# A change to a kernel

A Trainium2 kernel in Tile for eight cores. Each change is traced through the code before it is run; then its result is given, and at the end why.

## The inputs

From the reference program:

~~~python
kernel_name = 'mk_adj_preln_d4_adj_r2_6950bc'
~~~

The reference program's inputs, by name, type and shape, before any split over the cores:

~~~text
x: bfloat16 [3327, 64]
adj: bfloat16 [3327, 3327]
L0_gnn_W: bfloat16 [128, 64]
L0_gnn_b: bfloat16 [64]
L1_gnn_t: bfloat16 [1]
L1_gnn_B: bfloat16 [64, 64]
L1_gnn_W1: bfloat16 [65, 128]
L1_gnn_b1: bfloat16 [128]
L1_gnn_W2: bfloat16 [128, 64]
L1_gnn_b2: bfloat16 [64]
L2_gnn_weight: bfloat16 [64, 64]
L2_gnn_bias: bfloat16 [64]
L3_gnn_weight: bfloat16 [64, 64]
L3_gnn_bias: bfloat16 [64]
~~~

## The kernel

This version passes the check below. Parts that the changes do not touch are left out, as marked.

~~~python
import math
from contextlib import nullcontext
from concourse import mybir
import concourse.bass as bass
AF = mybir.ActivationFunctionType
ALU = mybir.AluOpType
AX = mybir.AxisListType
BF = mybir.dt.bfloat16
F32 = mybir.dt.float32
I16 = mybir.dt.int16
N = 3327
D = 64
R = 416
NT = 26
HOLE = 2912
EPS = 1e-5
TWO_T = 2.0 * math.atanh(1.0 - 1e-5)
BIG = float(2 ** 32)
KG = 72
TB = (2, 3, 0, 1)
def input_shard_spec():
    return {}
def kernel(tc, ins, outs):
# ... lines 24 to 27 left out
    with (
        tc.tile_pool(name="const", bufs=1) as cp,
        tc.tile_pool(name="keep", bufs=1) as kp,
        tc.tile_pool(name="work", bufs=2) as wp,
        tc.tile_pool(name="small", bufs=1) as sp,
        tc.tile_pool(name="psb", bufs=2, space=bass.MemoryType.PSUM) as pbig,
        tc.tile_pool(name="ps1", bufs=2, space=bass.MemoryType.PSUM) as pone,
        tc.tile_pool(name="pss", bufs=1, space=bass.MemoryType.PSUM) as psm,
    ):
        def big(dt=F32):
            w = 512 if dt == F32 else 1024
            return pbig.tile([128, 2, w], dt, name="big" + ("f" if dt == F32 else "h"), tag="big")
        def one():
            return pone.tile([128, 512], F32, name="one", tag="one")
        def acc():
            return [psm.tile([128, 512], F32, name="acc%d" % b, tag="acc%d" % b) for b in range(2)]
        def sm(shape, name, dt=F32):
            return sp.tile(shape, dt, name=name)
        pid = nc.sync.partition_id()
        row0 = nc.s_assert_within(pid * R - ((pid + 1) >> 3), 0, N - R,
                                  skip_runtime_bounds_check_because="pid is 0..7: the start is 416 pid, and 2911 for 7")
        row0 = nc.sync.snap(row0)
        piv = nc.vector.partition_id()
# ... lines 51 to 53 left out
        xloc = kp.tile([128, 4, D], BF, name="xloc")
        nc.sync.dma_start(out=xloc[:, 0:3, :], in_=x[bass.ds(row0, 384), :].rearrange("(t p) c -> p t c", p=128))
        nc.sync.dma_start(out=xloc[:, 3, :], in_=x[bass.ds(row0 + 384, 32), :].unsqueeze(0).to_broadcast([4, 32, 64]))
        slab = kp.tile([128, 4, 3328], BF, name="slab", tag="slab")
# ... lines 58 to 69 left out
        def load(name, src, shape, eng, keep=False):
            t = cp.tile(shape, BF, name=name)
            i = eng.dma_start(out=t[:], in_=src)
            if keep:
                tc.keep_in_program_order(i)
            return t
        W0 = ins["L0_gnn_W"]
        wab = cp.tile([64, 129], BF, name="wab")
# ... lines 78 to 87 left out
        w2 = load("w2", ins["L1_gnn_W2"][:, :], [128, 64], early)
        ident = cp.tile([128, 128], BF, name="ident")
        nc.gpsimd.memset(ident[:], 0.0)
        nc.gpsimd.affine_select(out=ident[:], in_=ident[:], compare_op=ALU.not_equal, fill=1.0, base=0,
                                pattern=[[-1, 128]], channel_multiplier=1)
        zt = cp.tile([128, 512], BF, name="zt")
        nc.vector.memset(zt[:], 0.0)
        epst = cp.tile([128, 1], F32, name="epst")
        nc.vector.memset(epst[:], EPS)
        sel = cp.tile([128, 4], BF, name="sel")
        nc.gpsimd.memset(sel[:], 1.0)
        nc.gpsimd.affine_select(out=sel[:], in_=sel[:], compare_op=ALU.is_ge, fill=0.0, base=0,
                                pattern=[[-32, 4]], channel_multiplier=1)
        nc.gpsimd.affine_select(out=sel[:], in_=sel[:], compare_op=ALU.is_ge, fill=0.0, base=31,
                                pattern=[[32, 4]], channel_multiplier=-1)
        blk = cp.tile([128, 1], F32, name="blk")
        nc.vector.tensor_copy(blk[:], sel[:, bass.ds(kb, 1)])
        h0 = kp.tile([128, 4, 66], BF, name="h0")
# ... lines 106 to 108 left out
        blk4 = cp.tile([128, 4], F32, name="blk4")
        nc.vector.memset(blk4[:], 1.0)
        nc.vector.tensor_copy(blk4[:, 3:4], blk[:])
        id4 = cp.tile([128, 32], BF, name="id4")
# ... lines 113 to 115 left out
        phalf = cp.tile([128, 4], F32, name="phalf")
        nc.gpsimd.memset(phalf[:], 0.5)
        wb65 = cp.tile([65, 65], F32, name="wb65")
        nc.gpsimd.memset(wb65[:], 0.0)
        nc.gpsimd.memset(wb65[64:65, 64:65], 1.0)
        nc.gpsimd.tensor_copy(wb65[0:64, 0:64], wab[:, 64:128])
        def warm(n, lhsT, rhs, ps):
            m, w = lhsT.shape[-1], rhs.shape[-1]
            for _ in range(n):
                nc.tensor.matmul(ps[0][0:m, 0:w], lhsT, rhs, start=True, stop=True)
        def bc(ap, n):
            return ap.unsqueeze(2).to_broadcast([128, n, D])
        def bt4(ap):
            return ap.unsqueeze(1).to_broadcast([128, 4, D])
        def own(T, t):
            if isinstance(T, list):
                return T[t // 2][:, 128 * (t % 2):128 * (t % 2) + 128]
            return T[:, 128 * t:128 * t + 128]
        def rep4(ap, K):
            return ap.unsqueeze(1).to_broadcast([K, 4, 32])
        def quad(ap):
            return ap.rearrange("c (k i) -> c k i", k=4)
        def sumsq(xc, ss, tag, split=(0, 1)):
            for t in TB:
                j = sp.tile([128, D], F32, name="junk%s%d" % (tag, t), tag="junk%d" % t)
                if t in split:
                    nc.vector.scalar_tensor_tensor(j[:], xc[:, t, :], 1.0, xc[:, t, :], ALU.mult, ALU.mult,
                                                   accum_out=ss[:, t:t + 1])
                else:
                    nc.scalar.activation(j[:], xc[:, t, :], AF.Square, accum_out=ss[:, t:t + 1])
        def rstd(xc, tag, split=(0, 1)):
            ss = sm([128, 4], "ss" + tag)
            sumsq(xc, ss, tag, split)
            rs = sm([128, 4], "rs" + tag)
            nc.scalar.activation(rs[:], ss[:], AF.Abs_reciprocal_sqrt, bias=epst[:], scale=1.0 / D)
            return rs
        def relu_scale(h, xc, rs):
            for t in TB:
                if t == 2:
                    nc.scalar.activation(h[:, t, :], xc[:, t, :], AF.Relu, scale=rs[:, t:t + 1])
                else:
                    nc.vector.tensor_scalar(h[:, t, :], xc[:, t, :], 0.0, rs[:, t:t + 1], ALU.max, ALU.mult)
        def mask_last(xc):
            nc.vector.tensor_scalar(xc[:, 3, :], xc[:, 3, :], blk[:, 0:1], None, ALU.mult)
        def transpose_own(h, K, f32=False):
            ps = [one(), one()]
            for t in range(3):
                o = (t % 2) * 128
                nc.tensor.matmul(ps[t // 2][0:K, o:o + 128], h[:, t, 0:K], (identf if f32 else ident)[:],
                                 start=True, stop=True)
            nc.tensor.matmul(ps[1][0:K, 128:160], h[:, 3, 0:K], (id4f if f32 else id4)[:], start=True, stop=True)
            return ps
        def evac_T(hT, ps, K, a, b):
            a(hT[:, 0:256], ps[0][0:K, 0:256])
            b(hT[:, 256:384], ps[1][0:K, 0:128])
            b(quad(hT[:, 384:512]), rep4(ps[1][0:K, 128:160], K))
        def gather(dst, src):
            with tc.collective(replica_groups=groups, shared_outs=[dst], sems=1) as cc:
                (recv,) = cc.sems
                cc.remote_dma_broadcast_einops(dst, src, remote_sem=recv, repeat="R p f -> S p R f")
                cc.wait_inc(recv, 16, acquire=[dst])
        def tcols(SG, K, j):
            if j < 24:
                return SG[0:K, j // 3, 128 * (j % 3):128 * (j % 3) + 128]
            return SGp[0:K, j - 24, :]
        def packed(g, K, name, eng):
            pk = kp.tile([128, 2, K], BF, name=name)
            s = [g[:, k:8:4, 3, 0:K] for k in range(4)]
            eng.tensor_tensor(pk[:], s[0], s[1], ALU.add)
            eng.tensor_tensor(pk[:], pk[:], s[2], ALU.add)
            eng.tensor_tensor(pk[:], pk[:], s[3], ALU.add)
            return pk
        def feat(g, pk, K, j):
            return g[:, j // 3, j % 3, 0:K] if j < 24 else pk[:, j - 24, 0:K]
        HALVES = ((0, 256), (256, R))
        def agg_mm(ps, M, lhsT, rhs, start, stop):
            for b, (lo, hi) in enumerate(HALVES):
                i = nc.tensor.matmul(ps[b][0:M, 0:hi - lo], lhsT, rhs[:, lo:hi], start=start, stop=stop)
            return i
        def evac_agg(ps, M, tag):
            aT = [sp.tile([M, 256], F32, name="aT%s%d" % (tag, b), tag="aT%d" % b) for b in range(2)]
            nc.scalar.copy(aT[0][:], ps[0][0:M, 0:256])
            nc.vector.tensor_copy(aT[1][:, 0:128], ps[1][0:M, 0:128])
            nc.vector.tensor_copy(quad(aT[1][:, 128:256]), rep4(ps[1][0:M, 128:160], M))
            return aT
        def aggregate(g, pk, wT, M):
            ps = acc()
            for j in range(NT):
                i = agg_mm(ps, M, feat(g, pk, M, j), wT[:, j, :], j == 0, j == NT - 1)
            return ps, i
        nc.scalar.preload_act_table(AF.Abs_reciprocal_sqrt)
        warm(10, ident[:], zt[:], acc())
        x0 = kp.tile([128, 4, D], F32, name="x0")
        nc.gpsimd.tensor_copy(x0[:], xloc[:])
        s = sm([128, 4], "s0")
        nc.vector.tensor_reduce(s[:], xloc[:], axis=AX.X, op=ALU.add)
        nm = sm([128, 4], "nm0")
        nc.vector.tensor_scalar(nm[:], s[:], -1.0 / D, None, ALU.mult)
        x0c = kp.tile([128, 4, D], F32, name="x0c")
        nc.vector.tensor_tensor(x0c[:], xloc[:], bc(nm[:], 4), ALU.add)
# ... lines 216 to 225 left out
        wl2 = load("wl2", ins["L2_gnn_weight"][:, :], [64, 64], nc.sync, True)
        bl2 = load("bl2", ins["L2_gnn_bias"][:].partition_broadcast(128), [128, 64], nc.sync, True)
        wl3 = load("wl3", ins["L3_gnn_weight"][:, :], [64, 64], nc.sync, True)
        bl3 = load("bl3", ins["L3_gnn_bias"][:].partition_broadcast(128), [128, 64], nc.sync, True)
        g0 = kp.tile([128, 8, 4, 66], BF, name="g0")
        gather(g0[:].rearrange("p r t c -> p r (t c)"), h0[:].rearrange("p t c -> p (t c)"))
        ps = transpose_own(h0, 64)
        hT0 = kp.tile([64, 512], BF, name="hT0")
        evac_T(hT0, ps, 64, nc.scalar.copy, nc.vector.tensor_copy)
        ps = big()
        for t in range(4):
            nc.tensor.matmul(ps[:, 0, t * 64:(t + 1) * 64], own(hT0[:], t), wab[:, 0:64], start=True, stop=True)
        A0 = kp.tile([128, 4, D], F32, name="A0")
# ... lines 239 to 241 left out
        btb = cp.tile([64, 64], BF, name="btb")
        nc.vector.tensor_copy(btb[:], bt_ps[0:64, 0, 0:64])
        btf = cp.tile([64, 64], F32, name="btf")
        nc.vector.tensor_copy(btf[:], btb[:])
        bts = cp.tile([64, 1], F32, name="bts")
        nc.vector.tensor_reduce(bts[:], btf[:], axis=AX.X, op=ALU.add)
        nc.vector.tensor_scalar(bts[:], bts[:], -1.0 / D, None, ALU.mult)
        btc = cp.tile([64, 64], F32, name="btc")
        nc.vector.tensor_scalar(btc[:], btf[:], bts[:, 0:1], None, ALU.add)
        pk0 = packed(g0, 65, "pk0", nc.gpsimd)
        spk = kp.tile([128, 2, 4, 128], BF, name="spk")
        for q in range(2):
            for t in range(4):
                nc.gpsimd.tensor_copy(quad(spk[:, q, t, :]),
                                      slab[:, t, :].rearrange("p (r s) -> p r s", s=R)[:, 4 * q:4 * q + 4, 384:416])
        adjT = kp.tile([128, NT, R], BF, name="adjT")
        aps = acc()
        agg_mm(aps, 65, h0[:, 0, 0:65], zt, True, False)
        for t in range(4):
            o = (t % 2) * 128
            nc.tensor.matmul(aps[t // 2][0:65, o:o + (128 if t < 3 else 32)], h0[:, t, 0:65],
                             (ident if t < 3 else id4)[:], start=False, stop=False)
        def adj_T(out_ps, j):
            for t in range(4):
                if j < 24:
                    c0 = R * (j // 3) + 128 * (j % 3)
                    src = slab[:, t, c0:c0 + 128]
                else:
                    src = spk[:, j - 24, t, :]
                w = 128 if t < 3 else 32
                nc.tensor.matmul(out_ps[:, 128 * t:128 * t + w], src, ident[:, 0:w], is_transpose=True,
                                 start=True, stop=True)
        k = 0
        for g in range(0, NT, 2):
# ... lines 276 to 279 left out
            else:
                ps = pone.tile([128, 1024], BF, name="oneh", tag="one")
# ... lines 282 to 287 left out
        aT = evac_agg(aps, 65, "0")
        ps = big()
# ... lines 290 to 294 left out
        deg = kp.tile([128, 4], F32, name="deg")
        nc.vector.tensor_scalar(deg[:], P0[:, :, 64], -1.0, None, ALU.add)
        z = kp.tile([128, 4, D], F32, name="z0")
        zr = kp.tile([128, 4, D], F32, name="zr")
# ... lines 299 to 302 left out
        for t in TB:
            nc.scalar.activation(zr[:, t, :], z[:, t, :], AF.Relu, accum_out=zm[:, t:t + 1])
            j = sp.tile([128, D], F32, name="junkz%d" % t, tag="junk%d" % t)
# ... lines 306 to 312 left out
        nc.vector.tensor_scalar(zm[:], zm[:], -1.0 / D, None, ALU.mult)
        nc.vector.tensor_tensor(z[:], zr[:], bc(zm[:], 4), ALU.add)
        x1c = kp.tile([128, 4, D], F32, name="x1c")
        for t in TB:
            x1i = nc.vector.scalar_tensor_tensor(x1c[:, t, :], z[:, t, :], zg[:, t:t + 1], x0c[:, t, :], ALU.mult, ALU.add)
        tri = cp.tile([128, 128], BF, name="tri")
        nc.gpsimd.memset(tri[:], 0.0)
        nc.gpsimd.affine_select(out=tri[:], in_=tri[:], compare_op=ALU.is_ge, fill=-128.0, base=0,
                                pattern=[[1, 128]], channel_multiplier=-1)
        nc.gpsimd.affine_select(out=tri[:], in_=tri[:], compare_op=ALU.not_equal, fill=16384.0, base=0,
                                pattern=[[-1, 128]], channel_multiplier=1)
        trib = cp.tile([128, 128], BF, name="trib")
        nc.gpsimd.affine_select(out=trib[:].rearrange("p (b i) -> p b i", b=4),
                                in_=tri[:].rearrange("p (b i) -> p b i", b=4), compare_op=ALU.is_ge, fill=0.0,
                                base=31, pattern=[[32, 4], [0, 32]], channel_multiplier=-1)
        esel = cp.tile([128, 160], BF, name="esel")
        nc.gpsimd.memset(esel[:], 0.0)
        nc.gpsimd.memset(esel[:, 31:32], 1.0)
        epk = cp.tile([128, 2, 128], BF, name="epk")
        nc.gpsimd.memset(epk[:], 0.0)
        for q in range(2):
            nc.gpsimd.tensor_copy(epk[:, q, 16 * q + 3:16 * q + 16:4], sel[:])
        upp = cp.tile([128, NT, 128], BF, name="upp")
        for a in range(0, 8, 2):
            uv = upp[:, 3 * a:3 * a + 6, :].rearrange("p (r t) m -> p r t m", t=3)
            nc.gpsimd.memset(uv, 0.0)
            nc.gpsimd.affine_select(out=uv, in_=uv, compare_op=ALU.is_ge, fill=-128.0, base=4 * a,
                                    pattern=[[4, 2], [1, 3], [0, 128]], channel_multiplier=-1)
        uv = upp[:, 24:26, :].rearrange("p q (k i) -> p q k i", k=4)
        nc.gpsimd.memset(upp[:, 24:26, :], 0.0)
        nc.gpsimd.affine_select(out=uv, in_=uv, compare_op=ALU.is_ge, fill=-128.0, base=3,
                                pattern=[[16, 2], [4, 4], [0, 32]], channel_multiplier=-1)
        st = kp.tile([128, R], BF, name="st")
        nc.gpsimd.memset(st[:], 0.0)
        nc.gpsimd.memset(st[32:60, :], 1.0)
        pm = cp.tile([KG, KG], BF, name="pm")
        nc.gpsimd.memset(pm[:], 0.0)
        nc.gpsimd.tensor_scalar(pm[:, 0:64], ident[0:KG, 0:64], -4.0, 0.0, ALU.mult, ALU.add)
        nc.gpsimd.tensor_copy(pm[:, 64:65], ident[0:KG, 64:65])
        nc.gpsimd.tensor_copy(pm[:, 65:67], ident[0:KG, 64:66])
        nc.gpsimd.tensor_scalar(pm[:, 67:68], ident[0:KG, 68:69], BIG, 0.0, ALU.mult, ALU.add)
        nc.gpsimd.tensor_scalar(pm[:, 68:69], ident[0:KG, 67:68], BIG, 0.0, ALU.mult, ALU.add)
        identf = cp.tile([128, 128], F32, name="identf")
        nc.gpsimd.tensor_copy(identf[:], ident[:])
        idf = identf[0:64, 0:64]
        id4f = cp.tile([128, 32], F32, name="id4f")
        nc.gpsimd.tensor_copy(id4f[:], id4[:])
        wl2f = cp.tile([66, 65], F32, name="wl2f")
        nc.gpsimd.memset(wl2f[:], 0.0)
        nc.gpsimd.memset(wl2f[64:66, 64:65], 1.0)
        nc.gpsimd.tensor_copy(wl2f[0:64, 0:64], wl2[:])
        wl3f = cp.tile([64, 64], F32, name="wl3f")
        nc.gpsimd.tensor_scalar(wl3f[:], wl3[:], float(2 ** 27), 0.0, ALU.mult, ALU.add)
        mask = kp.tile([128, NT, R], BF, name="mask", tag="slab")
        w3 = mask
        for g in range(0, NT, 2):
            nc.vector.tensor_scalar(mask[:, g:g + 2, :], adjT[:, g:g + 2, :], 0.0, None, ALU.not_equal)
        with tc.issue_after(post0.ins):
            sps = one()
# ... lines 372 to 374 left out
        nc.scalar.copy(st[0:32, :], sps[0:32, 0:R])
        def w3_tile(j, after, eng):
            ps = one()
            with tc.issue_after(after.ins):
                nc.tensor.matmul(ps[:, 0:R], (tri if j < 24 else trib)[:], mask[:, j, :], start=True, stop=False)
                nc.tensor.matmul(ps[:, 0:R], upp[:, j, :], st[:], start=False, stop=True)
            wi = w3[:, j, :].bitcast(I16)
            if eng is nc.scalar:
                nc.scalar.activation(wi, ps[:, 0:R], AF.Relu)
            else:
                nc.vector.tensor_scalar(wi, ps[:, 0:R], 0.0, None, ALU.max)
        rs = rstd(x1c, "1")
        mask_last(x1c)
        h1 = kp.tile([128, 4, D], BF, name="h1")
        relu_scale(h1, x1c, rs)
        tc.keep_in_program_order(nc.scalar.preload_act_table(AF.Tanh))
        g1 = kp.tile([128, 8, 4, D], BF, name="g1", tag="g")
        gather(g1[:].rearrange("p r t c -> p r (t c)"), h1[:].rearrange("p t c -> p (t c)"))
        x1 = kp.tile([128, 4, D], F32, name="x1")
        for t in TB:
            with tc.issue_after(x1i.ins):
                nc.vector.scalar_tensor_tensor(x1[:, t, :], zr[:, t, :], zg[:, t:t + 1], x0[:, t, :], ALU.mult, ALU.add)
        ps = transpose_own(h1, 64)
        hT1 = kp.tile([64, 512], BF, name="hT1")
        evac_T(hT1, ps, 64, nc.vector.tensor_copy, nc.vector.tensor_copy)
        ps = big()
        nc.tensor.matmul(ps[:, 0, 0:512], w1[:], hT1[:], start=True, stop=True)
        with tc.issue_after(x1i.ins):
            bias1 = cp.tile([128, 1], F32, name="bias1")
            nc.vector.scalar_tensor_tensor(bias1[:], w1t[:], tt[:, 0:1], b1[:], ALU.mult, ALU.add)
        t1 = kp.tile([128, 512], BF, name="t1")
        nc.scalar.activation(t1[:], ps[:, 0, 0:512], AF.Tanh, bias=bias1[:])
        tc.keep_in_program_order(nc.scalar.preload_act_table(AF.Abs_reciprocal_sqrt))
        for t in range(4):
            nc.tensor.matmul(ps[:, 1, 256 + t * 64:320 + t * 64], own(hT1[:], t), btb[:], start=True, stop=True)
        for t in range(4):
            nc.tensor.matmul(ps[:, 1, t * 64:(t + 1) * 64], own(t1[:], t), w2[:], start=True, stop=True)
        xb = kp.tile([128, 4, D], F32, name="xb")
        nc.vector.tensor_tensor(xb[:], ps[:, 1, 256:512].rearrange("p (t c) -> p t c", t=4), bc(deg[:], 4), ALU.mult)
        pre1 = kp.tile([128, 4, D], F32, name="pre1")
        nc.vector.tensor_tensor(pre1[:], x1[:], bt4(b2[:]), ALU.add)
        nc.vector.tensor_tensor(pre1[:], pre1[:], xb[:], ALU.subtract)
        nc.vector.tensor_tensor(pre1[:], ps[:, 1, 0:256].rearrange("p (t c) -> p t c", t=4), pre1[:], ALU.add)
        pms = sm([128, 4], "pms")
        nc.vector.tensor_reduce(pms[:], pre1[:], axis=AX.X, op=ALU.add)
        nc.vector.tensor_scalar(pms[:], pms[:], -1.0 / D, None, ALU.mult)
        pre1c = kp.tile([128, 4, D], F32, name="pre1c")
        nc.vector.tensor_tensor(pre1c[:], pre1[:], bc(pms[:], 4), ALU.add)
        pk1 = packed(g1, D, "pk1", nc.vector)
        aps, agg1 = aggregate(g1, pk1, adjT, 64)
        for j in range(4):
            w3_tile(j, agg1, nc.scalar)
        aT = evac_agg(aps, 64, "1")
        ps = big()
        for t in TB:
            pi = nc.tensor.matmul(ps[:, 0, t * 64:(t + 1) * 64], own(aT, t), btc[:], start=True, stop=True)
        ps2 = big()
        with tc.issue_after(pi.ins):
            for t in TB:
                pi = nc.tensor.matmul(ps2[:, 1, t * 64:(t + 1) * 64], own(aT, t), btf[:], start=True, stop=True)
        wps = acc()
        with tc.issue_after(pi.ins):
            warm(10, ident[:], zt[:], wps)
        x2c = kp.tile([128, 4, D], F32, name="x2c")
        for a in (2, 0):
            nc.vector.tensor_tensor(x2c[:, a:a + 2, :], ps[:, 0, a * 64:a * 64 + 128].rearrange("p (t c) -> p t c", t=2),
                                    pre1c[:, a:a + 2, :], ALU.add)
        rs = rstd(x2c, "2")
        x2 = kp.tile([128, 4, D], F32, name="x2")
        nc.vector.tensor_tensor(x2[:], ps2[:, 1, 0:256].rearrange("p (t c) -> p t c", t=4), pre1[:], ALU.add)
        h2 = kp.tile([128, 4, D], BF, name="h2")
        X = sm([128, 4], "X")
        def junk(t):
            return sp.tile([128, D], F32, name="junkX%d" % t, tag="junk%d" % t)
# ... lines 449 to 457 left out
        G = kp.tile([128, 4, KG], BF, name="G")
# ... lines 459 to 478 left out
        ps = transpose_own(G, KG)
        GT = kp.tile([KG, R], BF, name="GT")
        nc.scalar.copy(GT[:, 0:256], ps[0][0:KG, 0:256])
        nc.vector.tensor_copy(GT[:, 256:R], ps[1][0:KG, 0:160])
        GTr = kp.tile([64, 4, 32], BF, name="GTr")
        nc.gpsimd.tensor_copy(GTr[:], rep4(GT[0:64, 384:R], 64))
        SG = kp.tile([KG, 8, R], BF, name="SG")
        gather(SG[:], GT[:])
        SGp = kp.tile([KG, 2, 128], BF, name="SGp")
        nc.gpsimd.tensor_copy(SGp[:].rearrange("c q (k i) -> c (q k) i", k=4), SG[:, :, 384:R])
        GY = kp.tile([128, 8, 4, KG], BF, name="GY")
        gather(GY[:].rearrange("p r t c -> p r (t c)"), G[:].rearrange("p t c -> p (t c)"))
        ps = big()
        nc.tensor.matmul(ps[0:KG, 0, 0:R], pm[:], GT[:], start=True, stop=True)
        MT = kp.tile([KG, R], BF, name="MT")
        nc.scalar.copy(MT[:], ps[0:KG, 0, 0:R])
        for t in range(4):
            xwi = nc.tensor.matmul(ps[:, 1, t * 64:(t + 1) * 64], (GT[0:64, 128 * t:128 * t + 128] if t < 3 else GTr[:].rearrange("c k i -> c (k i)")), wl2[:], start=True, stop=True)
        xw = kp.tile([128, 4, D], F32, name="xw")
        nc.vector.tensor_tensor(xw[:], ps[:, 1, 0:256].rearrange("p (t c) -> p t c", t=4), bc(ab[:], 4), ALU.mult)
        c = sm([128, 4], "c")
        nc.vector.tensor_scalar(c[:], X[:], -1.0, 1.0, ALU.mult, ALU.add)
# ... lines 501 to 512 left out
        vall = kp.tile([128, NT, R], BF, name="vall")
        rvall = kp.tile([128, NT, R], BF, name="rvall")
# ... lines 515 to 517 left out
        steps = [(sum(steps[:i]), n) for i, n in enumerate(steps)]
        def pair_psum(n):
            if n == 2:
                ps = big()
                return [ps[:, 0, 0:R], ps[:, 1, 0:R]], ps[:, :, 0:R]
            ps = one()
            return [ps[:, 0:R]], ps[:, 0:R].unsqueeze(1)
        wps = acc()
        for g in range(0, NT, 2):
            n = 2
            ps = big()
            parts, ps = [ps[:, 0, 0:R], ps[:, 1, 0:R]], ps[:, :, 0:R]
            for k in range(n):
                ei = nc.tensor.matmul(parts[k], tcols(SG, 67, g + k), MT[0:67, :], start=True, stop=True)
            e2 = wp.tile([128, 2, R], F32, name="e2", tag="e2", bufs=3)
            nc.scalar.activation(e2[:, 0:n, :], ps, AF.Square)
            rv = rvall[:, g:g + n, :]
            v = vall[:, g:g + n, :]
            nc.vector.tensor_scalar(v, e2[:, 0:n, :], -1.0, 1e-12, ALU.add, ALU.max)
            nc.scalar.activation(rv, v, AF.Abs_reciprocal_sqrt)
            nc.vector.tensor_tensor(v, v, rv, ALU.mult)
            (nc.gpsimd if g < 22 else nc.vector).tensor_tensor(rv, rv, adjT[:, g:g + n, :], ALU.mult)
            warm(1, ident[:], vall[:, g, :], wps)
            if g // 2 in (1, 3, 5, 7, 9, 11):
                w3_tile(9 + g // 4, ei, nc.vector)
        tc.keep_in_program_order(nc.scalar.preload_act_table(AF.Ln))
        pky = packed(GY, 66, "pky", nc.gpsimd)
        Rps = acc()
        for g, n in steps:
            parts, ps = pair_psum(n)
            for k in range(n):
                j = g + k
                nc.tensor.matmul(parts[k], tcols(SG, 69, j), MT[0:69, :], start=True, stop=False)
                nc.tensor.matmul(parts[k], ident[:], vall[:, j, :], start=False, stop=True)
            L = wp.tile([128, 2, R], BF, name="L", bufs=3)
            nc.scalar.activation(L[:, 0:n, :], ps, AF.Ln)
            nc.vector.tensor_scalar(L[:, 0:n, :], L[:, 0:n, :], TWO_T, None, ALU.min)
            M = wp.tile([128, 2, R], BF, name="M", bufs=3)
            nc.vector.tensor_tensor(M[:, 0:n, :], L[:, 0:n, :], rvall[:, g:g + n, :], ALU.mult)
            for k in range(n):
                j = g + k
                last = agg_mm(Rps, 66, feat(GY, pky, 66, j), M[:, k, :], j == 0, j == NT - 1)
        tc.keep_in_program_order(nc.scalar.preload_act_table(AF.Tanh))
        for j in range(15, NT):
            w3_tile(j, last, nc.scalar if j < 21 else (nc.scalar, nc.vector)[j % 2])
        RT = evac_agg(Rps, 66, "2")
        pr, pr2 = big(), big()
        for t in TB:
            nc.tensor.matmul(pr[:, 1, t * 64:(t + 1) * 64], own(RT, t)[0:64, :], idf, start=True, stop=True)
        for t in TB:
            nc.tensor.matmul(pr2[:, 0, t * 65:(t + 1) * 65], own(RT, t), wl2f[:], start=True, stop=True)
        RW = pr2[:, 0, 0:260].rearrange("p (t c) -> p t c", t=4)
        Rr = pr[:, 1, 0:256].rearrange("p (t c) -> p t c", t=4)
        S = sm([128, 4], "S")
        RK = kp.tile([128, 4, D], F32, name="RK")
        for t in TB:
            j = sp.tile([128, D], F32, name="junkS%d" % t, tag="junk%d" % t)
# ... lines 575 to 580 left out
        T = kp.tile([128, 4, D], F32, name="T")
        for t in TB:
            nc.vector.scalar_tensor_tensor(T[:, t, :], xw[:, t, :], S[:, t:t + 1], RK[:, t, :], ALU.mult, ALU.add)
        vs = sm([128, 4], "vs")
        sumsq(T, vs, "T")
        vn = sm([128, 4], "vn")
        nc.gpsimd.tensor_tensor(vn[:], vs[:], phalf[:], ALU.pow)
# ... lines 588 to 594 left out
        Tc = kp.tile([128, 4, D], F32, name="Tc")
# ... lines 596 to 598 left out
        x3c = kp.tile([128, 4, D], F32, name="x3c")
        for t in TB:
            nc.vector.scalar_tensor_tensor(x3c[:, t, :], Tc[:, t, :], th[:, t:t + 1], x2c[:, t, :], ALU.mult, ALU.add)
        rs = rstd(x3c, "3", (0, 1, 2, 3))
        mask_last(x3c)
        h3 = kp.tile([128, 4, D], BF, name="h3")
        relu_scale(h3, x3c, rs)
        g3 = kp.tile([128, 8, 4, D], BF, name="g3", tag="g")
        gather(g3[:].rearrange("p r t c -> p r (t c)"), h3[:].rearrange("p t c -> p (t c)"))
        pre3 = kp.tile([128, 4, D], F32, name="pre3")
        for t in TB:
            nc.vector.scalar_tensor_tensor(pre3[:, t, :], T[:, t, :], th[:, t:t + 1], x2[:, t, :], ALU.mult, ALU.add)
        nc.vector.tensor_tensor(pre3[:], pre3[:], bt4(bl3[:]), ALU.add)
        mask_last(pre3)
        ps = transpose_own(pre3, 64, True)
        pT = kp.tile([64, R], F32, name="pT")
        nc.vector.tensor_copy(pT[:, 0:256], ps[0][0:64, 0:256])
        nc.vector.tensor_copy(pT[:, 256:R], ps[1][0:64, 0:160])
        pk3 = packed(g3, D, "pk3", nc.vector)
        fin = big()
        aps, _ = aggregate(g3, pk3, w3, 64)
        aT = sp.tile([64, R], F32, name="aT3")
        nc.scalar.copy(aT[:, 0:256], aps[0][0:64, 0:256])
        nc.scalar.copy(aT[:, 256:R], aps[1][0:64, 0:160])
        for t in range(4):
            o = fin[0:104, 0, t * 64:(t + 1) * 64]
            nc.tensor.matmul(o, pT[:, t:R:4], idf, start=True, stop=False)
            nc.tensor.matmul(o, aT[:, t:R:4], wl3f[:], start=False, stop=True)
        xo = kp.tile([104, 256], BF, name="xo")
        nc.vector.tensor_copy(xo[:], fin[0:104, 0, 0:256])
        xg = kp.tile([104, 8, 256], BF, name="xg")
        gather(xg[:], xo[:])
# ... lines 631 to 634 left out
~~~

## The check

Each version is built for the chip and then run in the instruction-level simulator with its race detector on. The run must end, and the outputs must be finite and agree with the reference within bounds. A version can fail by a data race, a semaphore race, a deadlock, NaN or inf, wrong values, a read of memory that it has not written, or a refusal by the build. The simulator fills memory that was never written with NaN and refuses most reads of bytes that still belong to an earlier tile. Tile gives a tile its slot at its first write; tiles of one tag take their slots in the order in which the code first writes them, while other ready work may be reordered; a deadlock over slots is found when the kernel is built. The race detector takes semaphore waits and drains, with what follows from them, as order. Queue order serves between TensorE's matmuls and transposes, except in the row-tile case below; on another engine it does not order a compute instruction's write after an earlier compute instruction's read, whatever the distance. It also counts as data races, when nothing orders them, two engines on one PSUM bank and 32-partition quadrant, reads included; two matmuls from different row tiles of one tiling mode into one bank and quadrant; and two Pool instructions in which different Q7 cores both read or both write the same 16 partitions, the cores being counted from each operand's start partition. A wait on an engine's compute instruction covers its earlier compute instructions. Most reads of SBUF or PSUM bytes last written under another tensor's name are refused, padding included.

## Change 1, to the kernel above

~~~diff
--- before.py
+++ after.py
@@ -43,6 +43,7 @@
             return [psm.tile([128, 512], F32, name="acc%d" % b, tag="acc%d" % b) for b in range(2)]
         def sm(shape, name, dt=F32):
             return sp.tile(shape, dt, name=name)
+        nc.scalar.preload_act_table(AF.Abs_reciprocal_sqrt)
         pid = nc.sync.partition_id()
         row0 = nc.s_assert_within(pid * R - ((pid + 1) >> 3), 0, N - R,
                                   skip_runtime_bounds_check_because="pid is 0..7: the start is 416 pid, and 2911 for 7")
@@ -157,13 +158,14 @@
                     nc.vector.tensor_scalar(h[:, t, :], xc[:, t, :], 0.0, rs[:, t:t + 1], ALU.max, ALU.mult)
         def mask_last(xc):
             nc.vector.tensor_scalar(xc[:, 3, :], xc[:, 3, :], blk[:, 0:1], None, ALU.mult)
+        tri_last = [None]
         def transpose_own(h, K, f32=False):
             ps = [one(), one()]
             for t in range(3):
                 o = (t % 2) * 128
                 nc.tensor.matmul(ps[t // 2][0:K, o:o + 128], h[:, t, 0:K], (identf if f32 else ident)[:],
                                  start=True, stop=True)
-            nc.tensor.matmul(ps[1][0:K, 128:160], h[:, 3, 0:K], (id4f if f32 else id4)[:], start=True, stop=True)
+            tri_last[0] = nc.tensor.matmul(ps[1][0:K, 128:160], h[:, 3, 0:K], (id4f if f32 else id4)[:], start=True, stop=True)
             return ps
         def evac_T(hT, ps, K, a, b):
             a(hT[:, 0:256], ps[0][0:K, 0:256])
@@ -183,8 +185,8 @@
             s = [g[:, k:8:4, 3, 0:K] for k in range(4)]
             eng.tensor_tensor(pk[:], s[0], s[1], ALU.add)
             eng.tensor_tensor(pk[:], pk[:], s[2], ALU.add)
-            eng.tensor_tensor(pk[:], pk[:], s[3], ALU.add)
-            return pk
+            i = eng.tensor_tensor(pk[:], pk[:], s[3], ALU.add)
+            return pk, i
         def feat(g, pk, K, j):
             return g[:, j // 3, j % 3, 0:K] if j < 24 else pk[:, j - 24, 0:K]
         HALVES = ((0, 256), (256, R))
@@ -198,15 +200,16 @@
             nc.vector.tensor_copy(aT[1][:, 0:128], ps[1][0:M, 0:128])
             nc.vector.tensor_copy(quad(aT[1][:, 128:256]), rep4(ps[1][0:M, 128:160], M))
             return aT
-        def aggregate(g, pk, wT, M):
+        def aggregate(g, pk, wT, M, mid=None):
             ps = acc()
             for j in range(NT):
+                if j == 8 and mid is not None:
+                    with tc.issue_after(i.ins):
+                        mid()
                 i = agg_mm(ps, M, feat(g, pk, M, j), wT[:, j, :], j == 0, j == NT - 1)
             return ps, i
-        nc.scalar.preload_act_table(AF.Abs_reciprocal_sqrt)
         warm(10, ident[:], zt[:], acc())
         x0 = kp.tile([128, 4, D], F32, name="x0")
-        nc.gpsimd.tensor_copy(x0[:], xloc[:])
         s = sm([128, 4], "s0")
         nc.vector.tensor_reduce(s[:], xloc[:], axis=AX.X, op=ALU.add)
         nm = sm([128, 4], "nm0")
@@ -248,12 +251,15 @@
         nc.vector.tensor_scalar(bts[:], bts[:], -1.0 / D, None, ALU.mult)
         btc = cp.tile([64, 64], F32, name="btc")
         nc.vector.tensor_scalar(btc[:], btf[:], bts[:, 0:1], None, ALU.add)
-        pk0 = packed(g0, 65, "pk0", nc.gpsimd)
+        pk0, pki = packed(g0, 65, "pk0", nc.gpsimd)
+        with tc.issue_after(pki.ins):
+            nc.gpsimd.tensor_copy(x0[:], xloc[:])
         spk = kp.tile([128, 2, 4, 128], BF, name="spk")
+        sl4 = slab[:].rearrange("p t (r s) -> p t r s", s=R)
         for q in range(2):
-            for t in range(4):
-                nc.gpsimd.tensor_copy(quad(spk[:, q, t, :]),
-                                      slab[:, t, :].rearrange("p (r s) -> p r s", s=R)[:, 4 * q:4 * q + 4, 384:416])
+            for t in range(0, 4, 2):
+                nc.vector.tensor_copy(spk[:, q, t:t + 2, :].rearrange("p t (k i) -> p t k i", k=4),
+                                      sl4[:, t:t + 2, 4 * q:4 * q + 4, 384:416])
         adjT = kp.tile([128, NT, R], BF, name="adjT")
         aps = acc()
         agg_mm(aps, 65, h0[:, 0, 0:65], zt, True, False)
@@ -315,54 +321,55 @@
         x1c = kp.tile([128, 4, D], F32, name="x1c")
         for t in TB:
             x1i = nc.vector.scalar_tensor_tensor(x1c[:, t, :], z[:, t, :], zg[:, t:t + 1], x0c[:, t, :], ALU.mult, ALU.add)
-        tri = cp.tile([128, 128], BF, name="tri")
-        nc.gpsimd.memset(tri[:], 0.0)
-        nc.gpsimd.affine_select(out=tri[:], in_=tri[:], compare_op=ALU.is_ge, fill=-128.0, base=0,
-                                pattern=[[1, 128]], channel_multiplier=-1)
-        nc.gpsimd.affine_select(out=tri[:], in_=tri[:], compare_op=ALU.not_equal, fill=16384.0, base=0,
-                                pattern=[[-1, 128]], channel_multiplier=1)
-        trib = cp.tile([128, 128], BF, name="trib")
-        nc.gpsimd.affine_select(out=trib[:].rearrange("p (b i) -> p b i", b=4),
-                                in_=tri[:].rearrange("p (b i) -> p b i", b=4), compare_op=ALU.is_ge, fill=0.0,
-                                base=31, pattern=[[32, 4], [0, 32]], channel_multiplier=-1)
-        esel = cp.tile([128, 160], BF, name="esel")
-        nc.gpsimd.memset(esel[:], 0.0)
-        nc.gpsimd.memset(esel[:, 31:32], 1.0)
-        epk = cp.tile([128, 2, 128], BF, name="epk")
-        nc.gpsimd.memset(epk[:], 0.0)
-        for q in range(2):
-            nc.gpsimd.tensor_copy(epk[:, q, 16 * q + 3:16 * q + 16:4], sel[:])
-        upp = cp.tile([128, NT, 128], BF, name="upp")
-        for a in range(0, 8, 2):
-            uv = upp[:, 3 * a:3 * a + 6, :].rearrange("p (r t) m -> p r t m", t=3)
-            nc.gpsimd.memset(uv, 0.0)
-            nc.gpsimd.affine_select(out=uv, in_=uv, compare_op=ALU.is_ge, fill=-128.0, base=4 * a,
-                                    pattern=[[4, 2], [1, 3], [0, 128]], channel_multiplier=-1)
-        uv = upp[:, 24:26, :].rearrange("p q (k i) -> p q k i", k=4)
-        nc.gpsimd.memset(upp[:, 24:26, :], 0.0)
-        nc.gpsimd.affine_select(out=uv, in_=uv, compare_op=ALU.is_ge, fill=-128.0, base=3,
-                                pattern=[[16, 2], [4, 4], [0, 32]], channel_multiplier=-1)
-        st = kp.tile([128, R], BF, name="st")
-        nc.gpsimd.memset(st[:], 0.0)
-        nc.gpsimd.memset(st[32:60, :], 1.0)
-        pm = cp.tile([KG, KG], BF, name="pm")
-        nc.gpsimd.memset(pm[:], 0.0)
-        nc.gpsimd.tensor_scalar(pm[:, 0:64], ident[0:KG, 0:64], -4.0, 0.0, ALU.mult, ALU.add)
-        nc.gpsimd.tensor_copy(pm[:, 64:65], ident[0:KG, 64:65])
-        nc.gpsimd.tensor_copy(pm[:, 65:67], ident[0:KG, 64:66])
-        nc.gpsimd.tensor_scalar(pm[:, 67:68], ident[0:KG, 68:69], BIG, 0.0, ALU.mult, ALU.add)
-        nc.gpsimd.tensor_scalar(pm[:, 68:69], ident[0:KG, 67:68], BIG, 0.0, ALU.mult, ALU.add)
-        identf = cp.tile([128, 128], F32, name="identf")
-        nc.gpsimd.tensor_copy(identf[:], ident[:])
-        idf = identf[0:64, 0:64]
-        id4f = cp.tile([128, 32], F32, name="id4f")
-        nc.gpsimd.tensor_copy(id4f[:], id4[:])
-        wl2f = cp.tile([66, 65], F32, name="wl2f")
-        nc.gpsimd.memset(wl2f[:], 0.0)
-        nc.gpsimd.memset(wl2f[64:66, 64:65], 1.0)
-        nc.gpsimd.tensor_copy(wl2f[0:64, 0:64], wl2[:])
-        wl3f = cp.tile([64, 64], F32, name="wl3f")
-        nc.gpsimd.tensor_scalar(wl3f[:], wl3[:], float(2 ** 27), 0.0, ALU.mult, ALU.add)
+        with tc.issue_after(pki.ins):
+            tri = cp.tile([128, 128], BF, name="tri")
+            nc.gpsimd.memset(tri[:], 0.0)
+            nc.gpsimd.affine_select(out=tri[:], in_=tri[:], compare_op=ALU.is_ge, fill=-128.0, base=0,
+                                    pattern=[[1, 128]], channel_multiplier=-1)
+            nc.gpsimd.affine_select(out=tri[:], in_=tri[:], compare_op=ALU.not_equal, fill=16384.0, base=0,
+                                    pattern=[[-1, 128]], channel_multiplier=1)
+            trib = cp.tile([128, 128], BF, name="trib")
+            nc.gpsimd.affine_select(out=trib[:].rearrange("p (b i) -> p b i", b=4),
+                                    in_=tri[:].rearrange("p (b i) -> p b i", b=4), compare_op=ALU.is_ge, fill=0.0,
+                                    base=31, pattern=[[32, 4], [0, 32]], channel_multiplier=-1)
+            esel = cp.tile([128, 160], BF, name="esel")
+            nc.gpsimd.memset(esel[:], 0.0)
+            nc.gpsimd.memset(esel[:, 31:32], 1.0)
+            epk = cp.tile([128, 2, 128], BF, name="epk")
+            nc.gpsimd.memset(epk[:], 0.0)
+            for q in range(2):
+                nc.gpsimd.tensor_copy(epk[:, q, 16 * q + 3:16 * q + 16:4], sel[:])
+            upp = cp.tile([128, NT, 128], BF, name="upp")
+            for a in range(0, 8, 2):
+                uv = upp[:, 3 * a:3 * a + 6, :].rearrange("p (r t) m -> p r t m", t=3)
+                nc.gpsimd.memset(uv, 0.0)
+                nc.gpsimd.affine_select(out=uv, in_=uv, compare_op=ALU.is_ge, fill=-128.0, base=4 * a,
+                                        pattern=[[4, 2], [1, 3], [0, 128]], channel_multiplier=-1)
+            uv = upp[:, 24:26, :].rearrange("p q (k i) -> p q k i", k=4)
+            nc.gpsimd.memset(upp[:, 24:26, :], 0.0)
+            nc.gpsimd.affine_select(out=uv, in_=uv, compare_op=ALU.is_ge, fill=-128.0, base=3,
+                                    pattern=[[16, 2], [4, 4], [0, 32]], channel_multiplier=-1)
+            st = kp.tile([128, R], BF, name="st")
+            nc.gpsimd.memset(st[:], 0.0)
+            nc.gpsimd.memset(st[32:60, :], 1.0)
+            pm = cp.tile([KG, KG], BF, name="pm")
+            nc.gpsimd.memset(pm[:], 0.0)
+            nc.gpsimd.tensor_scalar(pm[:, 0:64], ident[0:KG, 0:64], -4.0, 0.0, ALU.mult, ALU.add)
+            nc.gpsimd.tensor_copy(pm[:, 64:65], ident[0:KG, 64:65])
+            nc.gpsimd.tensor_copy(pm[:, 65:67], ident[0:KG, 64:66])
+            nc.gpsimd.tensor_scalar(pm[:, 67:68], ident[0:KG, 68:69], BIG, 0.0, ALU.mult, ALU.add)
+            nc.gpsimd.tensor_scalar(pm[:, 68:69], ident[0:KG, 67:68], BIG, 0.0, ALU.mult, ALU.add)
+            identf = cp.tile([128, 128], F32, name="identf")
+            nc.gpsimd.tensor_copy(identf[:], ident[:])
+            idf = identf[0:64, 0:64]
+            id4f = cp.tile([128, 32], F32, name="id4f")
+            nc.gpsimd.tensor_copy(id4f[:], id4[:])
+            wl2f = cp.tile([66, 65], F32, name="wl2f")
+            nc.gpsimd.memset(wl2f[:], 0.0)
+            nc.gpsimd.memset(wl2f[64:66, 64:65], 1.0)
+            nc.gpsimd.tensor_copy(wl2f[0:64, 0:64], wl2[:])
+            wl3f = cp.tile([64, 64], F32, name="wl3f")
+            nc.gpsimd.tensor_scalar(wl3f[:], wl3[:], float(2 ** 27), 0.0, ALU.mult, ALU.add)
         mask = kp.tile([128, NT, R], BF, name="mask", tag="slab")
         w3 = mask
         for g in range(0, NT, 2):
@@ -383,6 +390,17 @@
                 nc.scalar.activation(wi, ps[:, 0:R], AF.Relu)
             else:
                 nc.vector.tensor_scalar(wi, ps[:, 0:R], 0.0, None, ALU.max)
+        SG = kp.tile([128, 8, R], BF, name="SG")
+        SGp = kp.tile([128, 2, 128], BF, name="SGp")
+        MA = kp.tile([128, R], BF, name="MA")
+        MB = kp.tile([128, R], BF, name="MB")
+        pma = cp.tile([KG, KG], BF, name="pma")
+        with tc.issue_after(pki.ins):
+            nc.gpsimd.memset(SG[64:128], 0.0)
+            for o in (SGp, MA, MB):
+                nc.gpsimd.memset(o[64:128], 0.0)
+            nc.gpsimd.tensor_copy(pma[:], pm[:])
+            nc.gpsimd.memset(pma[:, 67:69], 0.0)
         rs = rstd(x1c, "1")
         mask_last(x1c)
         h1 = kp.tile([128, 4, D], BF, name="h1")
@@ -396,7 +414,7 @@
                 nc.vector.scalar_tensor_tensor(x1[:, t, :], zr[:, t, :], zg[:, t:t + 1], x0[:, t, :], ALU.mult, ALU.add)
         ps = transpose_own(h1, 64)
         hT1 = kp.tile([64, 512], BF, name="hT1")
-        evac_T(hT1, ps, 64, nc.vector.tensor_copy, nc.vector.tensor_copy)
+        evac_T(hT1, ps, 64, nc.vector.tensor_copy, nc.scalar.copy)
         ps = big()
         nc.tensor.matmul(ps[:, 0, 0:512], w1[:], hT1[:], start=True, stop=True)
         with tc.issue_after(x1i.ins):
@@ -405,25 +423,25 @@
         t1 = kp.tile([128, 512], BF, name="t1")
         nc.scalar.activation(t1[:], ps[:, 0, 0:512], AF.Tanh, bias=bias1[:])
         tc.keep_in_program_order(nc.scalar.preload_act_table(AF.Abs_reciprocal_sqrt))
-        for t in range(4):
-            nc.tensor.matmul(ps[:, 1, 256 + t * 64:320 + t * 64], own(hT1[:], t), btb[:], start=True, stop=True)
-        for t in range(4):
-            nc.tensor.matmul(ps[:, 1, t * 64:(t + 1) * 64], own(t1[:], t), w2[:], start=True, stop=True)
+        pk1, _ = packed(g1, D, "pk1", nc.vector)
+        def mid():
+            for t in range(4):
+                nc.tensor.matmul(p1[:, 1, 256 + t * 64:320 + t * 64], own(hT1[:], t), btb[:], start=True, stop=True)
+            for t in range(4):
+                nc.tensor.matmul(p1[:, 1, t * 64:(t + 1) * 64], own(t1[:], t), w2[:], start=True, stop=True)
+        p1 = ps
+        aps, agg1 = aggregate(g1, pk1, adjT, 64, mid)
         xb = kp.tile([128, 4, D], F32, name="xb")
-        nc.vector.tensor_tensor(xb[:], ps[:, 1, 256:512].rearrange("p (t c) -> p t c", t=4), bc(deg[:], 4), ALU.mult)
+        nc.vector.tensor_tensor(xb[:], p1[:, 1, 256:512].rearrange("p (t c) -> p t c", t=4), bc(deg[:], 4), ALU.mult)
         pre1 = kp.tile([128, 4, D], F32, name="pre1")
         nc.vector.tensor_tensor(pre1[:], x1[:], bt4(b2[:]), ALU.add)
         nc.vector.tensor_tensor(pre1[:], pre1[:], xb[:], ALU.subtract)
-        nc.vector.tensor_tensor(pre1[:], ps[:, 1, 0:256].rearrange("p (t c) -> p t c", t=4), pre1[:], ALU.add)
+        nc.vector.tensor_tensor(pre1[:], p1[:, 1, 0:256].rearrange("p (t c) -> p t c", t=4), pre1[:], ALU.add)
         pms = sm([128, 4], "pms")
         nc.vector.tensor_reduce(pms[:], pre1[:], axis=AX.X, op=ALU.add)
         nc.vector.tensor_scalar(pms[:], pms[:], -1.0 / D, None, ALU.mult)
         pre1c = kp.tile([128, 4, D], F32, name="pre1c")
         nc.vector.tensor_tensor(pre1c[:], pre1[:], bc(pms[:], 4), ALU.add)
-        pk1 = packed(g1, D, "pk1", nc.vector)
-        aps, agg1 = aggregate(g1, pk1, adjT, 64)
-        for j in range(4):
-            w3_tile(j, agg1, nc.scalar)
         aT = evac_agg(aps, 64, "1")
         ps = big()
         for t in TB:
@@ -432,9 +450,11 @@
         with tc.issue_after(pi.ins):
             for t in TB:
                 pi = nc.tensor.matmul(ps2[:, 1, t * 64:(t + 1) * 64], own(aT, t), btf[:], start=True, stop=True)
+        for j in range(4):
+            w3_tile(j, pi, nc.scalar)
         wps = acc()
         with tc.issue_after(pi.ins):
-            warm(10, ident[:], zt[:], wps)
+            warm(5, ident[:], zt[:], wps)
         x2c = kp.tile([128, 4, D], F32, name="x2c")
         for a in (2, 0):
             nc.vector.tensor_tensor(x2c[:, a:a + 2, :], ps[:, 0, a * 64:a * 64 + 128].rearrange("p (t c) -> p t c", t=2),
@@ -482,16 +502,16 @@
         nc.vector.tensor_copy(GT[:, 256:R], ps[1][0:KG, 0:160])
         GTr = kp.tile([64, 4, 32], BF, name="GTr")
         nc.gpsimd.tensor_copy(GTr[:], rep4(GT[0:64, 384:R], 64))
-        SG = kp.tile([KG, 8, R], BF, name="SG")
-        gather(SG[:], GT[:])
-        SGp = kp.tile([KG, 2, 128], BF, name="SGp")
-        nc.gpsimd.tensor_copy(SGp[:].rearrange("c q (k i) -> c (q k) i", k=4), SG[:, :, 384:R])
+        gather(SG[0:KG], GT[:])
+        nc.gpsimd.tensor_copy(SGp[0:KG].rearrange("c q (k i) -> c (q k) i", k=4), SG[0:KG, :, 384:R])
         GY = kp.tile([128, 8, 4, KG], BF, name="GY")
         gather(GY[:].rearrange("p r t c -> p r (t c)"), G[:].rearrange("p t c -> p (t c)"))
         ps = big()
-        nc.tensor.matmul(ps[0:KG, 0, 0:R], pm[:], GT[:], start=True, stop=True)
-        MT = kp.tile([KG, R], BF, name="MT")
-        nc.scalar.copy(MT[:], ps[0:KG, 0, 0:R])
+        nc.tensor.matmul(ps[0:KG, 0, 0:R], pma[:], GT[:], start=True, stop=True)
+        mbi = nc.tensor.matmul(ps[0:KG, 1, 0:R], pm[:], GT[:], start=True, stop=True)
+        nc.scalar.copy(MA[0:KG, :], ps[0:KG, 0, 0:R])
+        nc.vector.tensor_copy(MB[0:KG, :], ps[0:KG, 1, 0:R])
+        ps = big()
         for t in range(4):
             xwi = nc.tensor.matmul(ps[:, 1, t * 64:(t + 1) * 64], (GT[0:64, 128 * t:128 * t + 128] if t < 3 else GTr[:].rearrange("c k i -> c (k i)")), wl2[:], start=True, stop=True)
         xw = kp.tile([128, 4, D], F32, name="xw")
@@ -528,7 +548,7 @@
             ps = big()
             parts, ps = [ps[:, 0, 0:R], ps[:, 1, 0:R]], ps[:, :, 0:R]
             for k in range(n):
-                ei = nc.tensor.matmul(parts[k], tcols(SG, 67, g + k), MT[0:67, :], start=True, stop=True)
+                ei = nc.tensor.matmul(parts[k], tcols(SG, 128, g + k), MA[:], start=True, stop=True)
             e2 = wp.tile([128, 2, R], F32, name="e2", tag="e2", bufs=3)
             nc.scalar.activation(e2[:, 0:n, :], ps, AF.Square)
             rv = rvall[:, g:g + n, :]
@@ -537,17 +557,18 @@
             nc.scalar.activation(rv, v, AF.Abs_reciprocal_sqrt)
             nc.vector.tensor_tensor(v, v, rv, ALU.mult)
             (nc.gpsimd if g < 22 else nc.vector).tensor_tensor(rv, rv, adjT[:, g:g + n, :], ALU.mult)
-            warm(1, ident[:], vall[:, g, :], wps)
-            if g // 2 in (1, 3, 5, 7, 9, 11):
-                w3_tile(9 + g // 4, ei, nc.vector)
+            with tc.issue_after(ei.ins):
+                warm(1, ident[:], zt[:], wps)
+            if g < 24:
+                w3_tile(9 + g // 2, ei, nc.vector)
         tc.keep_in_program_order(nc.scalar.preload_act_table(AF.Ln))
-        pky = packed(GY, 66, "pky", nc.gpsimd)
+        pky, _ = packed(GY, 66, "pky", nc.gpsimd)
         Rps = acc()
         for g, n in steps:
             parts, ps = pair_psum(n)
             for k in range(n):
                 j = g + k
-                nc.tensor.matmul(parts[k], tcols(SG, 69, j), MT[0:69, :], start=True, stop=False)
+                nc.tensor.matmul(parts[k], tcols(SG, 128, j), MB[:], start=True, stop=False)
                 nc.tensor.matmul(parts[k], ident[:], vall[:, j, :], start=False, stop=True)
             L = wp.tile([128, 2, R], BF, name="L", bufs=3)
             nc.scalar.activation(L[:, 0:n, :], ps, AF.Ln)
@@ -558,8 +579,6 @@
                 j = g + k
                 last = agg_mm(Rps, 66, feat(GY, pky, 66, j), M[:, k, :], j == 0, j == NT - 1)
         tc.keep_in_program_order(nc.scalar.preload_act_table(AF.Tanh))
-        for j in range(15, NT):
-            w3_tile(j, last, nc.scalar if j < 21 else (nc.scalar, nc.vector)[j % 2])
         RT = evac_agg(Rps, 66, "2")
         pr, pr2 = big(), big()
         for t in TB:
@@ -581,6 +600,8 @@
         T = kp.tile([128, 4, D], F32, name="T")
         for t in TB:
             nc.vector.scalar_tensor_tensor(T[:, t, :], xw[:, t, :], S[:, t:t + 1], RK[:, t, :], ALU.mult, ALU.add)
+        wps = acc()
+        warm(2, identf[:], T[:].rearrange("p t c -> p (t c)"), wps)
         vs = sm([128, 4], "vs")
         sumsq(T, vs, "T")
         vn = sm([128, 4], "vn")
@@ -599,6 +620,7 @@
         x3c = kp.tile([128, 4, D], F32, name="x3c")
         for t in TB:
             nc.vector.scalar_tensor_tensor(x3c[:, t, :], Tc[:, t, :], th[:, t:t + 1], x2c[:, t, :], ALU.mult, ALU.add)
+        warm(2, identf[:], x3c[:].rearrange("p t c -> p (t c)"), wps)
         rs = rstd(x3c, "3", (0, 1, 2, 3))
         mask_last(x3c)
         h3 = kp.tile([128, 4, D], BF, name="h3")
@@ -611,19 +633,23 @@
         nc.vector.tensor_tensor(pre3[:], pre3[:], bt4(bl3[:]), ALU.add)
         mask_last(pre3)
         ps = transpose_own(pre3, 64, True)
+        for j in range(21, NT):
+            w3_tile(j, tri_last[0], (nc.scalar, nc.vector)[j % 2])
         pT = kp.tile([64, R], F32, name="pT")
         nc.vector.tensor_copy(pT[:, 0:256], ps[0][0:64, 0:256])
         nc.vector.tensor_copy(pT[:, 256:R], ps[1][0:64, 0:160])
-        pk3 = packed(g3, D, "pk3", nc.vector)
+        pk3, _ = packed(g3, D, "pk3", nc.vector)
         fin = big()
+        nc.tensor.matmul(fin[0:104, 0, 0:256], ident[:, 0:104], zt[:, 0:256], start=True, stop=False)
+        for t in range(4):
+            nc.tensor.matmul(fin[0:104, 0, t * 64:(t + 1) * 64], pT[:, t:R:4], idf, start=False, stop=False)
         aps, _ = aggregate(g3, pk3, w3, 64)
         aT = sp.tile([64, R], F32, name="aT3")
         nc.scalar.copy(aT[:, 0:256], aps[0][0:64, 0:256])
         nc.scalar.copy(aT[:, 256:R], aps[1][0:64, 0:160])
         for t in range(4):
             o = fin[0:104, 0, t * 64:(t + 1) * 64]
-            nc.tensor.matmul(o, pT[:, t:R:4], idf, start=True, stop=False)
-            nc.tensor.matmul(o, aT[:, t:R:4], wl3f[:], start=False, stop=True)
+            nc.tensor.matmul(o, aT[:, t:R:4], wl3f[:], start=False, stop=t == 3)
         xo = kp.tile([104, 256], BF, name="xo")
         nc.vector.tensor_copy(xo[:], fin[0:104, 0, 0:256])
         xg = kp.tile([104, 8, 256], BF, name="xg")
~~~

### Trace

1. The diff in order:
- The ACT preload moves to the top.
- `tri_last` records the last transpose.
- `packed` returns a pair.
- `aggregate` gains `mid`, called at j == 8.
- The `x0` copy moves behind `pki`.
- `spk` is filled on VectorE in four copies.
- The constants go inside `issue_after(pki.ins)`.
- `SG`, `SGp`, `MA`, `MB` become 128 partitions with zeroed tops; `pma` is new.
- `hT1` tails go to ScalarE.
- The `p1` matmuls move into `mid`.
- `w3_tile(0..3)` moves behind `pi`; warm counts change.
- `MT` splits into `MA`/`MB`, with a second `big()`.
- The main loop makes more w3 tiles; 21..25 move behind the pre3 transposes.
- `fin` gets one zero matmul with start.

2. Tuple callers: `pk0, pki`, `pk1, _`, `pky, _`, `pk3, _` are all unpacked. `mid` closes over `p1`, bound before `aggregate` runs; the local `ps` of `aggregate` does not shadow it. `i` at j == 8 is the second matmul of j = 7. Names resolve.

3. Is `x0` read before its new write? The printed readers are the `x1` ops, far later. Lines 216 to 225 and 239 to 241 are hidden; no printed line shows an earlier reader.

4. `spk`: 3328 = 8·416, so `sl4` is [128,4,8,416]. For q=0,t=0 both sides are [128,2,4,32]; q=1,t=2 takes r 4..8 and t 2..4. All 2·4·128 elements get written, from the same slab bytes as before. VectorE may read and write SBUF. Legal.

5. Could `issue_after(pki.ins)` form a cycle? `pki` needs `g0`, which needs `h0`. The wrapped Pool work makes `tri`, `upp`, `st`, `identf` and others, whose printed uses come after the first aggregation; `transpose_own(h0)` uses `ident` and `id4`, made earlier. There is no path back to `pki`.

6. `SG`: `nc.gpsimd.memset(SG[64:128], 0.0)`, then `gather(SG[0:KG], GT[:])` overwrites rows 0..71. Could a peer's remote write reach rows 64..71 before this core's memset? `dst` is in `shared_outs`, for which peers wait on the ready signals, and the memset is an earlier tracked write of that tile, so readiness follows it. Rows 72..127 stay zero under the name SG. Nothing is unwritten.

7. `SGp` is harder: Pool memsets [64:128], where core 0 takes 64..79, then Pool copies into [0:KG], where core 4 takes 64..71. That is two different cores writing one 16-partition group. The Trainium skill's GPSIMD page says consecutive Pool instructions are not a barrier between cores and a completion-semaphore wait is needed. Tile tracks the write-after-write on these overlapping bytes and makes all semaphores. In addition the copy waits for the SG gather, which lies behind the SG memset and a long chain through other engines. The overlap `st[:]` then `st[32:60]` has the same core shift and already needs such a wait. It closes, with a little doubt left.

8. `MA`, `MB`: Pool zeroes rows 64..127, ScalarE and VectorE then write rows 0..71 from different PSUM banks (bank 0 and bank 1 of one big tile). The cross-engine write order is tracked. Rows 0..63 come from the copies, so all 128 rows are written.

9. Values: `pm` columns 69..71 are zero, so MB rows 69..71 are zero and rows 0..68 equal old MT. `pma` also zeros columns 67 and 68, so MA rows 67..127 are zero and rows 0..66 equal old MT. Does zero times SG rows 67..71 give NaN? The old `pm[:]` by `GT[:]` contracted over all 72 rows with zero weights, so NaN there would have spread already. SG rows 72..127 and SGp likewise are zeros. The products match the old K=67 and K=69 contractions.

10. w3 coverage: j 0..3 stay. The loop gives `9 + g // 2` for g=0 → 9, g=10 → 14, g=22 → 20, g=24 none. The tail gives 21..25. Old coverage was 9..14 and 15..25; 4..8 lie in hidden lines in both. Every tile is made once, before `aggregate(g3, pk3, w3, 64)`.

11. Slots of tag `one` (two): `transpose_own(pre3)` takes both, and w3 21 is coded before the `pT` copies that free them. Is that a deadlock? The copies depend only on the transposes, not on w3; first writes keep code order (ps0, ps1, w21), and ready VectorE copies may be scheduled ahead. `tri_last[0]` also precedes. The slots drain, w21 reuses ps0's, and so on to w25.

12. Tag `big` (two slots of two banks): MA/MB tile, xw tile, then loop tiles; each has readers independent of later bigs. Later `pr`, `pr2`, then `fin`, which waits for the reads of `pr`. PSUM stays at 4+2+2 banks. Tag `acc`: `wps` after Rps holds acc0 until the x3c warm; nothing between needs acc, and `aggregate(g3...)` follows. No cycle.

13. Warm with `identf` and `T` viewed as [128,256] F32: output [128,256] is 1 KiB, one bank. The x3c warm reads before `mask_last(x3c)` writes; that WAR is tracked. Nobody reads `wps`.

14. `mid`: `p1` bank 1 gets btb columns 256..511 and w2 columns 0..255, each complete with start=True. The skill's PSUM page says `first_mm` clears bits, not data, so the finished columns survive. The aggregate accumulators are in other banks. Then `xb` reads after all eight.

15. `hT1`: VectorE reads ps[0], ScalarE reads ps[1] for two tails: separate banks. ScalarE takes PSUM input with a zero-step repeat; its bf16 output goes to SBUF. Legal, and a copy is in every table set by the skill's ScalarE page.

16. `fin`: the zero matmul covers 104 partitions × columns 0..255 with start=True, leaving bits set in four quadrants. Then four pT matmuls (t=0 → 0..63, t=3 → 192..255) add onto 0, and four aT matmuls add again. No second start clears the bank, so pT survives the whole aggregate. Only t=3 carries stop; by the skill's PSUM page `last_mm` has no observable effect. K=128 and K=64 matmuls share the bank: different tiling modes, so TensorE queue order serves rather than the row-tile rule. Sum is pT + aT·wl3f, as before.

17. The in-loop warm reads `zt` instead of `vall`, under `issue_after(ei.ins)`; its output is discarded. `mbi` has no printed reader.

18. Weighing: no certain fault was met. The riskiest new access is the Pool copy into `SGp[0:KG]` over the shifted memset, closed by the tracked write-after-write and the gather wait. Next are the slots of `one` around w3 21..25, closed by the pT copies' independence, and the partly stopped `fin` group. The forecast is a pass.

Verdict before the run: it passes the check (chance of passing: 77 in 100).

### Result

The version passed the check.

## Why change 1 passed

A near version read memory that it had not written, or went out of bounds:

~~~text
concourse.bass_interp.WorkerFailure: Worker process crashed during simulation: 1 (exit code 1), 2 (exit code 1), 3 (exit code 1), 4 (exit code 1), 5 (exit code 1), 6 (exit code 1), 7 (exit code 1), 8 (exit code 1)
Worker 1 raised RuntimeError: Attempt to read data for psum tensor bigf_857 (id: 35) accessed memory that's potentially conflicting with
- bigf_659 (line 39, id: 22)
(The other workers' errors are in this exception's `raised`, and on stderr.)
~~~

From that version to this one:

~~~diff
--- before.py
+++ after.py
@@ -510,7 +510,7 @@
         nc.tensor.matmul(ps[0:KG, 0, 0:R], pma[:], GT[:], start=True, stop=True)
         mbi = nc.tensor.matmul(ps[0:KG, 1, 0:R], pm[:], GT[:], start=True, stop=True)
+        nc.scalar.copy(MA[0:KG, :], ps[0:KG, 0, 0:R])
         nc.vector.tensor_copy(MB[0:KG, :], ps[0:KG, 1, 0:R])
         ps = big()
-        nc.scalar.copy(MA[0:KG, :], ps[0:KG, 0, 0:R])
         for t in range(4):
             xwi = nc.tensor.matmul(ps[:, 1, t * 64:(t + 1) * 64], (GT[0:64, 128 * t:128 * t + 128] if t < 3 else GTr[:].rearrange("c k i -> c (k i)")), wl2[:], start=True, stop=True)
~~~

The easiest place to break is the hand-over of the name `ps` around `ps = big()` between the `pma`/`pm` products and the `xw` products. The copies `nc.scalar.copy(MA[0:KG, :], ps[0:KG, 0, 0:R])` and `nc.vector.tensor_copy(MB[0:KG, :], ps[0:KG, 1, 0:R])` both stand before the rebinding, so each reads the tile that its matmul wrote: half 0 for `pma`, half 1 for `pm`.

In the near version only the `MA` copy moved below `ps = big()`. There `ps` names the new tile, of which the `xw` matmuls write only half 1, columns 0 to 255. The copy thus reads half 0 of a tile that nobody has written under that name, and those bytes still belong to an earlier `big` tile. The message says this: a read for `bigf_857` meets memory of `bigf_659`. That `bigf_857` is the tile of the new `ps` is likely; the message does not name the instruction.

The deciding rule comes from the check's statement and the message: most reads of bytes last written under another tensor's name are refused, this one among them. Tile orders accesses by tile, so it gives this read no matmul to wait for. What the near version would do on a chip was not run; its `MA` would take whatever half 0 of that slot held then.

The trace in hindsight. The forecast was right. Steps 8 and 12 carry the deciding place: step 8 pairs each copy with its bank of "one big tile", and step 12 lists the MA/MB tile before the `xw` tile, though neither says that the copies must stand before `ps = big()`. Step 18 names the `SGp` overlap as the riskiest access instead; the near run broke elsewhere.

Step 12 goes beyond the printed lines in "`pr2`, then `fin`, which waits for the reads of `pr`": `big` also serves any allocation in left-out lines, and the printed order alone does not give that wait. The pass settles, in the build, the doubt on the `one` slots and, in the simulator, the doubts on `SGp` and on `fin`. Steps 3 and 10 rested on left-out lines.

To carry over. When a change inserts a new `ps = big()` under a reused name, check for each read of `ps` which tile it names at that line and whether that tile's own matmuls wrote the half being read.
